# A change to a kernel

A Trainium2 kernel in raw Bass. Each change is traced through the code before it is run; then its result is given, and at the end why.

## The inputs

From the reference program:

~~~python
kernel_name = 'mk_flamingo_gated_d4_seqx_r8_b0d937'
~~~

The reference program's inputs, by name, type and shape:

~~~text
x: float32 [4, 256, 256]
ctx_1024: float32 [4, 256, 128]
g_xattn: float32 [4]
g_ffn: float32 [4]
L0_xattn_in_proj_w: float32 [256, 128]
L0_xattn_conv_w: float32 [256, 4]
L0_xattn_conv_b: float32 [256]
L0_xattn_x_proj_w: float32 [40, 256]
L0_xattn_dt_proj_w: float32 [256, 8]
L0_xattn_dt_proj_b: float32 [256]
L0_xattn_A_log: float32 [256, 16]
L0_xattn_D: float32 [256]
L0_ffn_w_gate: float32 [1024, 256]
L0_ffn_w_up: float32 [1024, 256]
L0_ffn_w_down: float32 [256, 1024]
L1_xattn_Wq: float32 [256, 2048]
L1_xattn_Wk: float32 [128, 2048]
L1_xattn_Wv: float32 [128, 2048]
L1_xattn_Wo: float32 [2048, 256]
L1_xattn_gq: float32 [128]
L1_xattn_gk: float32 [128]
L1_ffn_gate_w: float32 [16, 256]
L1_ffn_expert_gate_up: float32 [16, 352, 256]
L1_ffn_expert_down: float32 [16, 256, 176]
L1_ffn_shared_gate_up: float32 [1408, 256]
L1_ffn_shared_down: float32 [256, 704]
L1_ffn_shared_gate_vec: float32 [1, 256]
L2_xattn_Wq: float32 [128, 128]
L2_xattn_bq: float32 [128]
L2_xattn_Wk: float32 [128, 128]
L2_xattn_bk: float32 [128]
L2_ffn_W1: float32 [1024, 256]
L2_ffn_W2: float32 [256, 1024]
L2_ffn_W3: float32 [1024, 256]
L3_xattn_Wq: float32 [128, 128]
L3_xattn_bq: float32 [128]
L3_xattn_Wk: float32 [128, 128]
L3_xattn_bk: float32 [128]
L3_ffn_gate_weight: float32 [8, 256]
L3_ffn_gate_up_weights: float32 [8, 352, 256]
L3_ffn_down_weights: float32 [8, 256, 176]
L3_ffn_shared_gate_up: float32 [704, 256]
L3_ffn_shared_down: float32 [256, 352]
~~~

## The kernel

This version passes the check below. Parts that the changes do not touch are left out, as marked.

~~~python
def flamingo_kernel(nc, dram, out):
    import concourse.bass as bass
    from concourse import mybir
    from contextlib import ExitStack
    f32, bf16, f32r = mybir.dt.float32, mybir.dt.bfloat16, mybir.dt.float32r
    ALU, ACT = mybir.AluOpType, mybir.ActivationFunctionType
    AX = mybir.AxisListType.X
    P = 128
    DM, TOK, HALF = 256, 1024, 512
    NT, TH = TOK // P, HALF // P
    KC = DM // P
    NS = 16
    HEADS = 16
    HEADS2 = 2 * HEADS
    I0, I2 = 1024, 1024
    E1, F1, TOP1 = 16, 176, 4
    E3, F3, TOP3 = 8, 176, 2
    I1, I3 = 20 * F1, 10 * F3
    NJ = {1: -(-I1 // P), 2: I2 // P, 3: -(-I3 // P)}
    GU, WJ = 2 * KC * P, 2 * KC * P + DM
    J1A = 22
    MAGIC = 1.5 * 2.0 ** 23
    EPS = 1e-5
    SCALE = float(P) ** -0.5
    at = {"fixed": -(-nc.sbuf_base // 64) * 64}
    limit = nc.sbuf_usable_end
    def place(region, name, shape, dt=f32):
        size = 2 if dt == bf16 else 4
        for n in shape[1:]:
            size *= n
        size = -(-size // 64) * 64
        t = nc.alloc_sbuf_tensor_at(name, shape, dt, offset=at[region])
        at[region] += size
        assert at[region] <= limit, (name, at[region], limit)
        return t
    x = place("fixed", "x_res", [P, NT, DM])
    at["X0"] = at["fixed"]
    xn = [place("fixed", f"x_norm{h}", [P, TH, DM]) for h in range(2)]
# ... lines 39 to 41 left out
    ctxT = place("fixed", "ctx_T", [P, TOK])
# ... lines 43 to 45 left out
    small = place("fixed", "small_params", [P, 64])
# ... lines 47 to 49 left out
    ones = place("fixed", "ones", [P, P])
    tg = place("fixed", "tanh_gates", [P, 8])
    negA = place("fixed", "neg_A", [P, 2, NS])
    wabs = place("fixed", "w_abs", [P, 3])
# ... lines 54 to 84 left out
    w0raw = place("B0", "w0_raw", [P, 3, KC * I0])
# ... lines 86 to 99 left out
    m_in = place("Bm", "m_in_w", [P, DM])
    m_bc = place("Bm", "m_bc_w", [P, 2, 96])
    m_dt = place("Bm", "m_dt_w", [P, 2, 8])
    m_dtw = place("Bm", "m_dtw", [8, DM])
# ... lines 104 to 115 left out
    w_values = place("Wd", "w_abs_values", [P, KC * I0])
    wvT = place("W0", "a1_wvT", [P, HEADS // 2, P])
    sel_bc = place("W0", "sel_bc", [96, 2 * NS, P], bf16)
# ... lines 119 to 122 left out
    PT = place("W1", "a_PT", [P, 2, HALF])
# ... lines 124 to 134 left out
    AQ = KC * P + P
# ... lines 136 to 161 left out
    SOFTPLUS = [(dA[0][:, :, :], dBu[0][:, :, :], hC[0][:, :, :], dA[1][:, :, :]),
                (hst0[:, :, :], dBu[1][:, :, :], hC[1][:, :, :], zinv[:, :, :])]
    BC_PARTS = [[Bs[h][0:96, 256 * p:256 * (p + 1)].bitcast(bf16) for p in range(2)] for h in range(2)]
    c_gate, c_cw, c_cb, c_dtb, c_al, c_D, c_gq, c_gk, c_b = 0, 8, 16, 18, 20, 52, 54, 55, 56
    stack = ExitStack()
    ps = stack.enter_context(nc.psum_tensor("psum", [P, 8, 512], f32))
    psb = ps[:, :, :].bitcast(bf16)
    sems = {}
    def S(name):
        if name not in sems:
            sems[name] = stack.enter_context(nc.semaphore(name))
        return sems[name]
    LOADS = [
        ("x", x, 0, "x"), ("small", small, 0, "small"), ("ctxT", ctxT, 0, "ctx"), ("m_in", m_in, 0, "ctx"),
        ("m_bc", m_bc, 0, "ssm"), ("m_dt", m_dt, 0, "ssm"), ("m_dtw", m_dtw, 0, "ssm"), ("sel_bc", sel_bc, 0, "ssm"),
        ("ident", ident, 0, "ident"), ("w0raw", w0raw, 0, "w0"), ("wvT0", wvT, 0, "value"), ("wo0", wo, 0, "value"),
        ("identb", identb, 0, "const"), ("ctk", ctk, 0, "const"), ("had", had, 0, "const"),
        ("wk", wk, 0, "qk"), ("wq", wq, 0, "qk"),
        ("wvT1", wvT, 0.5, "value"), ("wo1", wo, 0.5, "value"),
        ("sel1", sel[1], 3, "route"), ("f1r", fr[1], 3, "route"), ("f1a", f1a, 3, "f1a"),
        ("f1b", f1b, 4, "f1b"), ("am2q", aw[0], 4, "map"), ("am2k", aw[1], 4, "map"), ("f2w", f2w, 4, "f2"),
        ("am3q", aw[2], 4, "map"), ("am3k", aw[3], 4, "map"),
        ("sel3", sel[3], 5, "route"), ("f3r", fr[3], 5, "route"), ("f3w", f3w, 5, "f3"),
    ]
    load_count = {name: (group, 16 * sum(1 for _, _, s2, g2 in LOADS if g2 == group and s2 <= step))
                  for name, _, step, group in LOADS}
    ORDER = ["M", ("F0", 0), ("F0", 1), "A1", "F"]
    POOL_STEPS = [k for k, s in enumerate(ORDER) if s in ("A1", "M")]
    def begin(eng, k):
        if k:
            eng.wait_ge(S("pe_step"), k)
            eng.wait_ge(S("act_step"), k)
            eng.wait_ge(S("dve_step"), k)
            done = sum(1 for s in POOL_STEPS if s < k)
            if done:
                eng.wait_ge(S("pool_step"), done)
    def loaded(eng, *names):
        for n in names:
            group, count = load_count[n]
            eng.wait_ge(S("ld_" + group), count)
    def chain(eng, sem):
        n = [0]
        def link(ins):
            n[0] += 1
            ins.then_inc(S(sem), 1)
            eng.wait_ge(S(sem), n[0])
        return link
    def bc(ap, shape):
        return ap.to_broadcast(shape)
    gate_col = {"M": 0, "F0": 4, "A1": 1, "F1": 5, "A2": 2, "F2": 6, "A3": 3, "F3": 7}
    ln_index = {s: i + 1 for i, s in enumerate([(b, h) for b in ("M", "F0", "A1", "F1") for h in range(2)])}
# ... lines 213 to 217 left out
    FT = [(l, h, 2 * (l - 1) + h, j) for l in (1, 2, 3) for h in range(2) for j in range(NJ[l])]
    FN = len(FT)
    FIRST = [G0[l] + h * NJ[l] for l in (1, 2, 3) for h in range(2)] + [FN]
    ROUTED = [2 * NJ[1] if 2 * NJ[1] <= g < G0[3] else g if g < 2 * NJ[1] else g - 2 * NJ[2] for g in range(FN + 1)]
    beside = {}
    def put(place_, *what):
        beside.setdefault(place_, []).append(what)
    def put_norm(p, l, h, d=1):
        put(p, "stats", (f"F{l}", h))
        put(p + d, "normalise", (f"F{l}", h))
        put(p + 2 * d + 1, "xT", l, h, 0)
        put(p + 3 * d + 1, "xT", l, h, 1)
        if l != 2:
            put(p + 4 * d + 1, "logits", l, h)
            put(p + 5 * d + 1, "route", l, h)
            put(p + 7 * d + 1, "cmbT", l, h)
    def put_attention(p, l, h, d=1):
        put(p, "residual", l - 1, h)
        put(p + d, "stats", (f"A{l}", h))
        put(p + 2 * d, "normalise", (f"A{l}", h))
        put(p + 3 * d, "aT", l, h, 0)
        put(p + 4 * d, "aT", l, h, 1)
        put(p + 5 * d, "apply", l, h, 0)
        put(p + 6 * d, "apply", l, h, 1)
        put_norm(p + 7 * d, l, h, d)
    def put_map(p, l):
        for s_ in range(14):
            put(p, "map", l, s_)
            if 2 <= s_ % 7 < 6:
                put(p + 1, "map_norm", l, s_)
                p += 2
            p += 2
# ... lines 250 to 268 left out
    VALUE_AT = [2 * v for v in range(HEADS // 2)] + [NS + 6 + v for v in range(HEADS // 2)]
    def raw_w(l, j):
        if l == 1:
            return f1a[:, j, :] if j < J1A else f1b[:, j - J1A, :]
        return (f2w if l == 2 else f3w)[:, j, :]
    block = stack.enter_context(nc.Block())
    @block.sync
    def _(sp):
        reached = 0
        for name, dst, step, group in LOADS:
            if step > reached:
# ... lines 280 to 283 left out
                elif step == 0.5:
                    sp.wait_ge(S("wvo_copied"), HEADS // 2)
                else:
                    begin(sp, step)
# ... lines 288 to 295 left out
    def _(pe):
        mm = nc.tensor.matmul
        def transpose_norm(h, s, banks=(2, 3)):
            pe.wait_ge(S("ln_done"), ln_index[s])
            for c in range(KC):
                for t in range(TH):
                    last = nc.tensor.transpose(ps[:, banks[c], t * P:(t + 1) * P], xn[h][:, t, c * P:(c + 1) * P], ident[:, :])
            last.then_inc(S("xT_psum"), 1)
        def mm3(out, wh, wl, xh, xl, start, stop, **kw):
            mm(out, wh, xh, start=start, stop=False, **kw)
            mm(out, wh, xl, start=False, stop=False, **kw)
            return mm(out, wl, xh, start=False, stop=stop, **kw)
        def ssm(k):
            loaded(pe, "ctxT", "m_in", "sel_bc")
            for h in range(2):
                for e in range(2):
                    last = mm(ps[:, 4 * h + e, :], m_in[:, e * P:(e + 1) * P], ctxT[:, h * HALF:(h + 1) * HALF], start=True, stop=True)
                last.then_inc(S("m_x"), 1)
            loaded(pe, "m_bc", "m_dt", "m_dtw")
            for h in range(2):
                pe.wait_ge(S("m_u"), h + 1)
                for e in range(2):
                    mm(ps[0:96, 2 + 4 * h, :], m_bc[:, e, :], u[h][:, e, :], start=e == 0, stop=e == 1)
                for e in range(2):
                    last = mm(ps[0:8, 3 + 4 * h, :], m_dt[:, e, :], u[h][:, e, :], start=e == 0, stop=e == 1)
                last.then_inc(S("m_dbl"), 1)
                pe.wait_ge(S("m_dts"), h + 1)
                for e in range(2):
                    last = mm(ps[:, 4 * h + e, :], m_dtw[:, e * P:(e + 1) * P], dts[:, :], start=True, stop=True)
                last.then_inc(S("m_dpre"), 1)
            pe.wait_ge(S("m_bcs"), 2)
            pe.wait_ge(S("m_xs"), 2)
            pe.wait_ge(S("wabs_part"), 1)
            pe.wait_ge(S("ones_set"), 1)
            mm(ps[:, 7, 256:259], ones[:, :], wabs[:, 0:3], start=True, stop=True).then_inc(S("wabs_sum"), 1)
            def broadcast_B(g):
                if g >= 2:
                    pe.wait_ge(S("m_Bcopy"), g - 1)
                mm(ps[:, 2 + g % 2, :], sel_bc[:, g % NS, :], bcs[g // NS][:, :], start=True, stop=True).then_inc(S("m_B"), 1)
            def output(h):
                pe.wait_ge(S("m_yz"), h + 1)
                for t in range(TH):
                    b, lb = t // 2, t % 2
                    for e in range(2):
                        last = nc.tensor.transpose(ps[:, 6 + t // 2, (t % 2) * DM + e * P:(t % 2) * DM + (e + 1) * P],
                                                   u[h][:, e, b * DM + lb * P:b * DM + (lb + 1) * P], ident[:, :])
                return last
            loaded(pe, "wvT0", "wo0")
            pe.wait_ge(S("w_scales"), 1)
            broadcast_B(0)
            broadcast_B(1)
            broadcast_B(2)
            for g in range(2 * NS + 1):
                if g + 3 < 2 * NS:
                    broadcast_B(g + 3)
                if g < 2 * NS:
                    if g >= 2:
                        pe.wait_ge(S("m_hC"), g - 1)
                    mm(ps[:, 4 + g % 2, :], sel_bc[:, NS + g % NS, :], bcs[g // NS][:, :], start=True, stop=True).then_inc(S("m_C"), 1)
                if g:
                    pe.wait_ge(S("m_hC"), g)
                    if g == NS + 1:
                        pe.wait_ge(S("m_y_read"), 1)
                    for e in range(2):
                        last = mm(ps[:, e, :], ident[:, :], hC[(g - 1) % 2][:, e, :], start=(g - 1) % NS == 0, stop=(g - 1) % NS == NS - 1)
                    last.then_inc(S("m_y"), 1)
                if g in VALUE_AT:
                    v = VALUE_AT.index(g)
                    if v == HEADS // 2:
                        loaded(pe, "wvT1", "wo1")
                        pe.wait_ge(S("m_res"), 1)
                    if v >= 2:
                        pe.wait_ge(S("wvo_copied"), v - 1)
                    mm(ps[:, 6 + v % 2, 0:DM], wvT[:, v % (HEADS // 2), :], wo[:, v % (HEADS // 2), :], start=True, stop=True).then_inc(S("wvo_psum"), 1)
                if g == NS + 2:
                    pe.wait_ge(S("wvo_copied"), HEADS // 2)
                    output(0).then_inc(S("m_out"), 1)
            pe.wait_ge(S("wvo_copied"), HEADS)
            output(1).then_inc(S("pe_step"), 1)
        def ffn0(k, h):
            loaded(pe, "identb")
            pe.wait_ge(S("q_xq"), h + 1)
            for c in range(KC):
                for t in range(TH):
                    last = nc.tensor.transpose(psb[:, 2, c * HALF + t * P:c * HALF + (t + 1) * P],
# ... lines 381 to 383 left out
            def down(t):
# ... lines 385 to 396 left out
                for j in range(I0 // P):
                    last = mm(ps[:, t % 2, 0:DM], hqT[:, j, :], w0q[2][:, j * DM:(j + 1) * DM], start=j == 0, stop=j == I0 // P - 1)
                last.then_inc(S("q_down"), 1)
                return last
            for t in range(TH):
                for n in range(2):
                    g = 2 * (h * TH + t) + n
                    for w, b0, free in ((0, 3, "q_sg"), (1, 5, "q_h")):
# ... lines 405 to 408 left out
                        for c in range(KC):
                            last = mm(ps[:, b0 + n, :], xqT[:, c, t * P:(t + 1) * P],
                                      w0q[w][:, c * I0 + n * 512:c * I0 + (n + 1) * 512], start=c == 0, stop=c == KC - 1)
                        last.then_inc(S("q_gate" if w == 0 else "q_up"), 1)
# ... lines 413 to 442 left out
            def norm_transpose(i):
                g = i
                pe.wait_ge(S("a_qsq"), g + 1)
                pe.wait_ge(S("a_ql"), g + 1)
                for t in range(TH):
                    last = mm(ps[:, 6, t:t + 1], qsq[:, t * P:(t + 1) * P], ones[:, 0:1], start=True, stop=True)
                last.then_inc(S("a_qn"), 1)
                pe.wait_ge(S("a_ktok"), g + 1)
                for t in range(TH):
                    last = nc.tensor.transpose(ps[:, 7, t * P:(t + 1) * P], ktok[:, t * P:(t + 1) * P], ident[:, :])
                last.then_inc(S("a_kt"), 1)
# ... lines 454 to 506 left out
        def use_bank7(w):
            n = bank7.index(w)
            if n:
                pe.wait_ge(S("b7_free"), n)
        def side(place_):
            for w in beside.get(place_, ()):
                kind = w[0]
                if kind == "xT" or kind == "aT":
                    _, l, h, c = w
                    use_bank7(w)
                    pe.wait_ge(S("ln_done"), ln_index[("F" if kind == "xT" else "A") + str(l), h])
                    src = xn[0 if (kind, l, h) == ("xT", 1, 0) else 1]
                    for t in range(TH):
# ... lines 520 to 567 left out
        def ffns(k):
# ... lines 569 to 583 left out
            def combine(g):
                l, h, q, j = FT[g]
                if l == 2:
                    return
                if j == 0:
                    pe.wait_ge(S("b7_free"), bank7.index(("cmbT", l, h)) + 1)
                    loaded(pe, f"sel{l}")
                if ROUTED[g]:
                    pe.wait_ge(S("f_h"), ROUTED[g])
                mm(ps[:, 6, :], sel[l][:, j, :], cmbT[h][:, :], start=True, stop=True).then_inc(S("f_cw"), 1)
            def down(g):
                l, h, q, j = FT[g]
                if j == 0 and q:
                    pe.wait_ge(S("x_added"), q)
                pe.wait_ge(S("f_wd"), g + 1)
                pe.wait_ge(S("f_hl"), g + 1)
                for t in range(TH):
                    sl = slice(t * P, (t + 1) * P)
                    last = mm3(ps[:, t // 2, (t % 2) * DM:(t % 2 + 1) * DM], hh[g % 2][:, sl], hl[g % 2][:, sl],
                               wdh[g % 3][:, :], wdl[g % 3][:, :], j == 0 and t % 2 == 0, j == NJ[l] - 1, skip_group_check=True)
                last.then_inc(S("f_down"), 1)
            side(-1)
            for g in range(FN + 2):
# ... lines 607 to 615 left out
                side(2 * g + 1)
        loaded(pe, "ident")
        for k, s in enumerate(ORDER):
            begin(pe, k)
            if s == "A1":
                attn1(k)
            elif s == "M":
                ssm(k)
            elif s == "F":
                ffns(k)
# ... lines 626 to 628 left out
    def _(act):
        A = nc.scalar.activation
        link = chain(act, "act_chain")
        def copy(out_, in_):
            return A(out_, in_, ACT.Copy)
        def norm_T(n, banks, dst):
            act.wait_ge(S("xT_psum"), n)
            for c in range(KC):
                last = copy(dst[:, c, :], ps[:, banks[c], :])
            last.then_inc(S("xT_hi"), 1)
        def ssm(k):
            for h in range(2):
# ... lines 641 to 644 left out
                last.then_inc(S("m_xcopy"), 1)
            loaded(act, "small")
            A(tg[:, :], small[:, c_gate:c_gate + 8], ACT.Tanh)
            link(A(negA[:, :, :], small[:, c_al:c_al + 32].rearrange("p (e n) -> p e n", e=2), ACT.Exp))
            link(A(negA[:, :, :], negA[:, :, :], ACT.Copy, scale=-1.0))
            for h in range(2):
                act.wait_ge(S("m_conv"), h + 1)
                for e in range(2):
                    last = A(u[h][:, e, :], dlt[h][:, e, :], ACT.Silu, bias=small[:, c_cb + e:c_cb + e + 1])
                last.then_inc(S("m_u"), 1)
            for h in range(2):
                act.wait_ge(S("m_dbl"), h + 1)
                if h:
                    act.wait_ge(S("m_dpre"), h)
                copy(dts[:, :], ps[0:8, 3 + 4 * h, :]).then_inc(S("m_dts"), 1)
                copy(BC_PARTS[h][0], ps[0:96, 2 + 4 * h, :]).then_inc(S("m_p1"), 1)
                act.wait_ge(S("m_dpre"), h + 1)
                for e in range(2):
                    last = A(dlt[h][:, e, :], ps[:, 4 * h + e, :], ACT.Identity, bias=small[:, c_dtb + e:c_dtb + e + 1])
                last.then_inc(S("m_xs"), 1)
            act.wait_ge(S("ln_done"), 2)
            for h in range(2):
                A(xn[h][:, :, :], xn[h][:, :, :], ACT.Silu).then_inc(S("m_z"), 1)
            loaded(act, "w0raw")
            for i in range(3):
                last = A(w_values[:, :], w0raw[:, i, :], ACT.Abs, accum_out=wabs[:, i:i + 1])
                if i < 2:
                    link(last)
            last.then_inc(S("wabs_part"), 1)
            for h in range(2):
                y, w, lnw, inv = SOFTPLUS[h]
                act.wait_ge(S("m_xs"), h + 1)
                link(A(y, dlt[h][:, :, :], ACT.Abs))
                A(y, y, ACT.Exp, scale=-1.0).then_inc(S("m_ex"), 1)
            for h in range(2):
                y, w, lnw, inv = SOFTPLUS[h]
                act.wait_ge(S("m_w"), h + 1)
                A(lnw, w, ACT.Ln).then_inc(S("m_ln"), 1)
            for h in range(2):
                y, w, lnw, inv = SOFTPLUS[h]
                act.wait_ge(S("m_ln"), h + 1)
                A(inv, lnw, ACT.Exp, scale=-1.0).then_inc(S("m_lnw"), 1)
            def copy_B(g):
                act.wait_ge(S("m_B"), g + 1)
                if g >= 3:
                    act.wait_ge(S("m_dBu"), g - 2)
                copy(Bs[g % 3][:, :], ps[:, 2 + g % 2, :]).then_inc(S("m_Bcopy"), 1)
            act.wait_ge(S("m_bcs"), 2)
            copy_B(0)
            copy_B(1)
            for g in range(2 * NS):
                h, n = g // NS, g % NS
                if n == 0:
                    act.wait_ge(S("m_du"), h + 1)
# ... lines 699 to 704 left out
                last.then_inc(S("m_dA"), 1)
                if g + 2 < 2 * NS:
                    copy_B(g + 2)
                if g - 2 in VALUE_AT:
                    v = VALUE_AT.index(g - 2)
                    act.wait_ge(S("wvo_psum"), v + 1)
                    copy(wvo[:, v, :], ps[:, 6 + v % 2, 0:DM]).then_inc(S("wvo_copied"), 1)
            act.wait_ge(S("w_scales"), 1)
            for i in range(3):
                A(w0raw[:, i, :], w0raw[:, i, :], ACT.Identity, scale=winv[:, i:i + 1], bias=magic[:, :]).then_inc(S("w0_round"), 1)
            copy(mask_small[:, 0:8], tg[:, :]).then_inc(S("act_step"), 1)
        def ffn0(k, h):
# ... lines 717 to 719 left out
            for t in range(TH + 1):
                g = h * TH + t
                if t < TH:
                    if g >= 2:
                        act.wait_ge(S("q_h"), 2 * (g - 1))
                    for n in range(2):
                        act.wait_ge(S("q_gate"), 2 * g + n + 1)
                        A(sg0[g % 2][:, n * 512:(n + 1) * 512], ps[:, 3 + n, :], ACT.Silu,
                          scale=qs[:, t:t + 1]).then_inc(S("q_sg"), 1)
                if t:
# ... lines 730 to 737 left out
        def attn1(k):
            copy(ch[:, :], ctxT[:, :]).then_inc(S("a_ch"), 1)
            def parts(i):
                g = i
                if i >= 2:
                    act.wait_ge(S("a_q"), g - 1)
                    act.wait_ge(S("a_w"), g - 1)
                copy(awh[i % 2][:, 0:KC * P].rearrange("p (c n) -> p c n", c=KC), wq[:, :, (i % HEADS) * P:(i % HEADS + 1) * P])
                copy(awh[i % 2][:, KC * P:AQ], wk[:, (i % HEADS) * P:(i % HEADS + 1) * P]).then_inc(S("a_wh"), 1)
            def value_parts(i):
                g = i
                if i >= 2:
                    act.wait_ge(S("a_out"), i - 1)
                copy(voh[i % 2][:, :], wvo[:, i % HEADS, :]).then_inc(S("a_voh"), 1)
            def squares(i):
                g = i
                act.wait_ge(S("a_k"), g + 1)
                if i:
                    act.wait_ge(S("a_qn"), g)
                A(ksq[:, :], ps[:, 7, :], ACT.Square).then_inc(S("a_ksq"), 1)
                act.wait_ge(S("a_q"), g + 1)
                act.wait_ge(S("a_rks"), g + 1)
                A(qsq[:, :], ps[:, 6, :], ACT.Square).then_inc(S("a_qsq"), 1)
                if i > 1:
                    act.wait_ge(S("a_s"), g - 1)
                copy(qh[i % 2][:, :], ps[:, 6, :]).then_inc(S("a_qh"), 1)
            def keys_hi(i):
                g = i
                act.wait_ge(S("a_kt"), g + 1)
                act.wait_ge(S("gqk_ready"), 1)
                A(kh[:, :], ps[:, 7, :], ACT.Copy, scale=gqk[:, :]).then_inc(S("a_kh"), 1)
            def ac_hi(i):
                g = i
                act.wait_ge(S("a_ac"), g + 1)
                if i:
                    act.wait_ge(S("a_out"), i)
                copy(ah[:, :], ps[:, 4, :]).then_inc(S("a_ah"), 1)
# ... lines 775 to 810 left out
        def bank7_put(w):
            act.wait_ge(S("b7_put"), bank7.index(w) + 1)
        def side(place_):
            for w in beside.get(place_, ()):
# ... lines 815 to 832 left out
                elif kind == "map":
                    _, l, s_ = w
                    b, s_ = s_ // 7, s_ % 7
                    if s_ < 2:
                        bank7_put(w)
                        A(aqk[s_][:, :], ps[:, 7, :], ACT.Identity,
                          bias=small[:, c_b + 2 * (l - 2) + s_:c_b + 2 * (l - 2) + s_ + 1]).then_inc(S("b7_free"), 1)
                    elif s_ < 6:
                        act.wait_ge(S("am_nb"), 8 * (l - 2) + 4 * b + s_ - 1)
                        A(aP[:, :], ps[:, 7, 0:DM], ACT.Exp, bias=am[:, 1:2], accum_out=am[:, 2:3]).then_inc(S("am_exp"), 1)
        def ffns(k):
            def gu_hi(g):
                l, h, q, j = FT[g]
                if j == 0:
                    loaded(act, {1: "f1a", 2: "f2w", 3: "f3w"}[l])
                if l == 1 and j == J1A:
                    loaded(act, "f1b")
                if g >= 2:
                    act.wait_ge(S("f_gu"), g - 1)
                copy(wgh[g % 2][:, :], raw_w(l, j)[:, 0:GU]).then_inc(S("f_wgh"), 1)
            def d_hi(g):
                l, h, q, j = FT[g]
                if l == 2 and j == 0:
                    act.wait_ge(S("w2_mixed"), 2)
                if g >= 3:
                    act.wait_ge(S("f_down"), g - 2)
                copy(wdh[g % 3][:, :], raw_w(l, j)[:, GU:WJ]).then_inc(S("f_wdh"), 1)
            def rows_hi(g):
                if FT[g][0] == 2:
                    act.wait_ge(S("f_m"), g + 1)
                else:
                    act.wait_ge(S("f_h"), ROUTED[g] + 1)
                if g >= 2:
                    act.wait_ge(S("f_down"), g - 1)
                copy(hh[g % 2][:, :], sg[g % 2][:, :]).then_inc(S("f_hh"), 1)
# ... lines 868 to 873 left out
            for g in range(FN + 1):
# ... lines 875 to 877 left out
                if g < FN:
                    act.wait_ge(S("f_gu"), g + 1)
                    if g >= 2:
                        act.wait_ge(S("f_hl"), g - 1)
                    A(sg[g % 2][:, :], ps[:, 2 + 2 * (g % 2), :], ACT.Silu).then_inc(S("f_sg"), 1)
                side(2 * g)
                if first:
# ... lines 885 to 901 left out
    def _(dve):
        V = nc.vector
        link = chain(dve, "dve_chain")
        n_tail = [0]
        def stats(h):
            n_tail[0] += 1
            for t in range(TH):
                last = V.bn_stats(bst[:, t, :], x[:, h * TH + t, :])
            link(last)
            for t in range(TH):
                last = V.bn_aggr(mv[:, t, :], bst[:, t, :])
            link(last)
            V.tensor_scalar(ve[:, :], mv[:, :, 1], EPS, None, ALU.add).then_inc(S("ln_var"), 1)
        def normalise(h, dst):
            dve.wait_ge(S("ln_rstd"), n_tail[0])
            for t in range(TH):
                last = V.tensor_scalar(dst[:, t, :], x[:, h * TH + t, :], mv[:, t, 0:1], rstd[:, t:t + 1],
                                       ALU.subtract, ALU.mult)
            last.then_inc(S("ln_done"), 1)
        def tail(h):
            stats(h)
            normalise(h, xn[h])
        def residual(s, h, bank=0):
            xv = x[:, h * TH:(h + 1) * TH, :].rearrange("p t d -> p (t d)")
            c = gate_col[s]
            link(V.scalar_tensor_tensor(xv, ps[:, bank:bank + 2, :].rearrange("p a n -> p (a n)"), tg[:, c:c + 1], xv, ALU.mult, ALU.add))
        def done(s, h, k):
            V.tensor_copy(mask_small[:, 8:9], epsc[:, :]).then_inc(S("dve_step"), 1)
            dve.wait_ge(S("act_step"), k + 1)
            tail(h)
        def x_lo(n, banks, hi, lo):
            dve.wait_ge(S("xT_hi"), n)
            for c in range(KC):
                last = V.tensor_tensor(lo[:, c, :], ps[:, banks[c], :], hi[:, c, :].bitcast(f32), ALU.subtract)
            last.then_inc(S("xT_ready"), 1)
        def quantise_weights():
            dve.wait_ge(S("wabs_sum"), 1)
            link(V.tensor_scalar(wscale[:, :], ps[:, 7, 256:259], 1.0 / (DM * I0), EPS, ALU.mult, ALU.add))
            V.reciprocal(winv[:, :], wscale[:, :]).then_inc(S("w_scales"), 1)
            dve.wait_ge(S("w_scales"), 1)
        def quantise(i):
            dve.wait_ge(S("w0_round"), i + 1)
            link(V.tensor_scalar(w0raw[:, i, :], w0raw[:, i, :], MAGIC, 1.0, ALU.subtract, ALU.min))
            V.tensor_scalar(w0q[i][:, :], w0raw[:, i, :], -1.0, None, ALU.max).then_inc(S("w0_ready"), 1)
            dve.wait_ge(S("w0_ready"), i + 1)
        def ssm(k):
            for h in range(2):
                last = V.memset(xpad[h][:, :, :, 0:3], 0.0)
            last.then_inc(S("m_pad"), 1)
            V.memset(ones[:, :], 1.0).then_inc(S("ones_set"), 1)
            V.memset(epsc[:, :], EPS)
            V.memset(magic[:, :], MAGIC)
            V.memset(mhalf[:, :], -0.5).then_inc(S("mhalf_set"), 1)
            loaded(dve, "small")
            V.tensor_scalar(gqk[:, :], small[:, c_gq:c_gq + 1], small[:, c_gk:c_gk + 1], SCALE, ALU.mult, ALU.mult).then_inc(S("gqk_ready"), 1)
            for h in range(2):
                dve.wait_ge(S("m_xcopy"), h + 1)
                other = (dA[0], dA[1])[h]
                for e in range(2):
                    for c in range(4):
                        w = small[:, c_cw + 4 * e + c:c_cw + 4 * e + c + 1]
                        src = xpad[h][:, e, :, c:c + DM]
                        dst = (other, dlt[h])[c % 2][:, e, :].rearrange("p (b l) -> p b l", b=2)
                        prev = (other, dlt[h])[(c + 1) % 2][:, e, :].rearrange("p (b l) -> p b l", b=2)
                        if c == 0:
                            link(V.tensor_scalar(dst, src, w, None, ALU.mult))
                        elif c < 3 or e == 0:
                            link(V.scalar_tensor_tensor(dst, src, w, prev, ALU.mult, ALU.add))
                        else:
                            V.scalar_tensor_tensor(dst, src, w, prev, ALU.mult, ALU.add).then_inc(S("m_conv"), 1)
            loaded(dve, "x")
            tail(0)
            tail(1)
            for h in range(2):
                r1, r2 = dBu[1][0:96, 0, :], dBu[1][0:96, 1, :]
                p1, p2 = BC_PARTS[h]
                dve.wait_ge(S("m_p1"), h + 1)
                link(V.tensor_tensor(r1, ps[0:96, 2 + 4 * h, :], p1, ALU.subtract))
                link(V.tensor_copy(p2, r1))
                link(V.tensor_tensor(r2, r1, p2, ALU.subtract))
                V.tensor_copy(bcs[h][0:32, :], p1[0:32, :])
                V.tensor_copy(bcs[h][32:64, :], p2[32:64, :])
                V.tensor_copy(bcs[h][64:96, :], r2[64:96, :]).then_inc(S("m_bcs"), 1)
                dve.wait_ge(S("m_bcs"), h + 1)
            for h in range(2):
                y, w, lnw, inv = SOFTPLUS[h]
                dve.wait_ge(S("m_ex"), h + 1)
                V.tensor_scalar(w, y, 1.0, None, ALU.add).then_inc(S("m_w"), 1)
                dve.wait_ge(S("m_w"), h + 1)
                link(V.scalar_tensor_tensor(du[h][:, :, :], w, 1.0, y, ALU.subtract, ALU.subtract))
            for h in range(2):
                y, w, lnw, inv = SOFTPLUS[h]
                dve.wait_ge(S("m_ln"), h + 1)
                link(V.scalar_tensor_tensor(dlt[h][:, :, :], dlt[h][:, :, :], 0.0, lnw, ALU.max, ALU.add))
            def delta(h):
                y, w, lnw, inv = SOFTPLUS[h]
                dve.wait_ge(S("m_lnw"), h + 1)
                link(V.tensor_tensor(du[h][:, :, :], du[h][:, :, :], inv, ALU.mult))
                link(V.tensor_tensor(dlt[h][:, :, :], dlt[h][:, :, :], du[h][:, :, :], ALU.subtract))
                if h == 0:
                    for i in range(2):
                        V.memset(dA[i][:, :, :].rearrange("p e (b l) -> p (e b) l", b=2)[:, :, 0:1], 0.0)
                V.tensor_tensor(du[h][:, :, :], dlt[h][:, :, :], u[h][:, :, :], ALU.mult).then_inc(S("m_du"), 1)
            delta(0)
            quantise_weights()
            delta(1)
            def gated(h):
                dve.wait_ge(S("m_y"), (h + 1) * NS)
                for e in range(2):
                    last = V.scalar_tensor_tensor(dlt[h][:, e, :], u[h][:, e, :], small[:, c_D + e:c_D + e + 1], ps[:, e, :], ALU.mult, ALU.add)
                last.then_inc(S("m_y_read"), 1)
                dve.wait_ge(S("m_y_read"), h + 1)
                dve.wait_ge(S("m_z"), h + 1)
                for e in range(2):
                    last = V.tensor_tensor(u[h][:, e, :].rearrange("p (b l) -> p b l", b=2), dlt[h][:, e, :].rearrange("p (b l) -> p b l", b=2),
                                           xn[h][:, :, :].rearrange("p (b e) l -> p e b l", e=2)[:, e], ALU.mult)
                last.then_inc(S("m_yz"), 1)
            flat = "p e t -> p (e t)"
            for g in range(2 * NS + 1):
                if g < 2 * NS:
                    dve.wait_ge(S("m_dA"), g + 1)
                    dve.wait_ge(S("m_dBu"), g + 1)
                    if g >= 2:
                        dve.wait_ge(S("m_hC"), g - 1)
                    V.tensor_tensor_scan(hst[g % 2][:, :, :].rearrange(flat), dA[g % 2][:, :, :].rearrange(flat),
                                         dBu[g % 2][:, :, :].rearrange(flat), 0.0, ALU.mult, ALU.add).then_inc(S("m_h"), 1)
                if g:
                    dve.wait_ge(S("m_h"), g)
                    dve.wait_ge(S("m_C"), g)
                    if g >= 3:
                        dve.wait_ge(S("m_y"), g - 2)
                    V.tensor_tensor(hC[(g - 1) % 2][:, :, :], hst[(g - 1) % 2][:, :, :], bc(ps[:, 4 + (g - 1) % 2, :].unsqueeze(1), [P, 2, HALF]),
                                    ALU.mult).then_inc(S("m_hC"), 1)
                if g == NS + 1:
                    gated(0)
                if g == NS + 4:
                    dve.wait_ge(S("m_out"), 1)
                    residual("M", 0, 6)
                    V.tensor_copy(mask_small[:, 12:13], epsc[:, :]).then_inc(S("m_res"), 1)
                if g == NS + 5:
                    stats(0)
                if g == NS + 6:
                    normalise(0, xn[0])
            gated(1)
            quantise(0)
            dve.wait_ge(S("pe_step"), k + 1)
            residual("M", 1, 6)
            done("M", 1, k)
        def ffn0(k, h):
            x_h = xn[h]
            am_, s_, r_, su = qs[:, 4:8], qs[:, 8:12], qs[:, 12:16], qs[:, 16:20]
            dve.wait_ge(S("ln_done"), ln_index[("F0", h)])
            link(V.tensor_reduce(am_, x_h[:, :, :], AX, ALU.max, apply_absolute_value=True))
            link(V.tensor_scalar(s_, am_, 1.0 / 127.0, EPS, ALU.mult, ALU.add))
            link(V.reciprocal(r_, s_))
# ... lines 1057 to 1063 left out
            def out(t):
                g = h * TH + t
                dve.wait_ge(S("q_down"), g + 1)
                xv = x[:, g, :]
                V.scalar_tensor_tensor(xv, ps[:, t % 2, 0:DM], qs[:, 20 + t:21 + t], xv, ALU.mult, ALU.add).then_inc(S("q_out"), 1)
# ... lines 1069 to 1100 left out
        def attn1(k):
            dve.wait_ge(S("a_ch"), 1)
            V.tensor_tensor(cl[:, :], ctxT[:, :], ch[:, :].bitcast(f32), ALU.subtract).then_inc(S("a_ctx"), 1)
            x_lo(1, (6, 7), xTh, xTl)
            stats(1)
            def key_norms(i):
                g = i
                dve.wait_ge(S("a_ksq"), g + 1)
                if i:
                    dve.wait_ge(S("a_rk"), g)
                V.tensor_reduce(rks[:, :], ksq[:, :].rearrange("p (t d) -> p t d", t=TH), AX, ALU.add).then_inc(S("a_rks"), 1)
            def queries_lo(i):
                g = i
                dve.wait_ge(S("a_qh"), g + 1)
                V.tensor_tensor(ql[i % 2][:, :], ps[:, 6, :], qh[i % 2][:, :].bitcast(f32), ALU.subtract).then_inc(S("a_ql"), 1)
            def keys_scaled(i):
                g = i
                dve.wait_ge(S("a_rk"), g + 1)
                if i:
                    dve.wait_ge(S("a_kt"), g)
                V.tensor_tensor(ktok[:, :].rearrange("p (t d) -> p t d", t=TH), ps[:, 7, :].rearrange("p (t d) -> p t d", t=TH),
                                bc(rk[:, :].unsqueeze(2), [P, TH, P]), ALU.mult).then_inc(S("a_ktok"), 1)
            def query_norms(i):
                g = i
                dve.wait_ge(S("a_qn"), g + 1)
                if i:
                    dve.wait_ge(S("a_rq"), g)
                V.tensor_copy(rqs[:, :], ps[:, 6, 0:TH]).then_inc(S("a_rqs"), 1)
            def keys_lo(i):
                g = i
                dve.wait_ge(S("a_kh"), g + 1)
                V.scalar_tensor_tensor(kl[:, :], ps[:, 7, :], gqk[:, :], kh[:, :].bitcast(f32), ALU.mult, ALU.subtract).then_inc(S("a_kT"), 1)
            def ac_lo(i):
                dve.wait_ge(S("a_ah"), i + 1)
                V.tensor_tensor(al[:, :], ps[:, 4, :], ah[:, :].bitcast(f32), ALU.subtract).then_inc(S("a_al"), 1)
# ... lines 1136 to 1177 left out
        def take_logits(l, h):
            e = E1 if l == 1 else E3
            nl = e + 1 if l == 1 else e
            V.tensor_copy(rl[:, :, 0:nl], ps[:, 7, 0:TH * 32].rearrange("p (t n) -> p t n", t=TH)[:, :, 0:nl]).then_inc(S("b7_free"), 1)
            dve.wait_ge(S("b7_free"), bank7.index(("logits", l, h)) + 1)
            V.memset(rp[:, :, e:24], -1.0)
            link(V.tensor_reduce(rc[:, 0, :], rl[:, :, 0:e], AX, ALU.max))
            V.tensor_tensor(rw[:, :, 0:e], rl[:, :, 0:e], bc(rc[:, 0, :].unsqueeze(2), [P, TH, e]), ALU.subtract).then_inc(S("f_shift"), 1)
# ... lines 1186 to 1213 left out
        def bank7_put(w):
            dve.wait_ge(S("b7_put"), bank7.index(w) + 1)
# ... lines 1216 to 1291 left out
            def weighted(g):
                dve.wait_ge(S("f_m"), g + 1)
                dve.wait_ge(S("f_cw"), ROUTED[g] + 1)
                V.tensor_tensor(sg[g % 2][:, :], sg[g % 2][:, :], ps[:, 6, :], ALU.mult).then_inc(S("f_h"), 1)
# ... lines 1296 to 1329 left out
    def _(pool):
        G = nc.gpsimd
        n_rstd = [0]
        def rstd_of():
            n_rstd[0] += 1
            pool.wait_ge(S("ln_var"), n_rstd[0])
            G.tensor_tensor(rstd[:, :], ve[:, :], mhalf[:, :], ALU.pow).then_inc(S("ln_rstd"), 1)
        def parts(i):
            g = i
            pool.wait_ge(S("a_wh"), g + 1)
            G.tensor_tensor(awl[i % 2][:, 0:KC * P].rearrange("p (c n) -> p c n", c=KC), wq[:, :, (i % HEADS) * P:(i % HEADS + 1) * P],
                            awh[i % 2][:, 0:KC * P].bitcast(f32).rearrange("p (c n) -> p c n", c=KC), ALU.subtract)
            G.tensor_tensor(awl[i % 2][:, KC * P:AQ], wk[:, (i % HEADS) * P:(i % HEADS + 1) * P], awh[i % 2][:, KC * P:AQ].bitcast(f32),
                            ALU.subtract).then_inc(S("a_w"), 1)
        def value_parts(i):
            pool.wait_ge(S("a_voh"), i + 1)
            G.tensor_tensor(vol[i % 2][:, :], wvo[:, i % HEADS, :], voh[i % 2][:, :].bitcast(f32), ALU.subtract).then_inc(S("a_vol"), 1)
        def norms(i):
            g = i
            pool.wait_ge(S("a_rks"), g + 1)
            if i:
                pool.wait_ge(S("a_ktok"), g)
            G.tensor_scalar(rk[:, :], rks[:, :], 1.0 / P, EPS, ALU.mult, ALU.add).then_inc(S("a_rk_var"), 1)
            pool.wait_ge(S("a_rk_var"), g + 1)
            G.tensor_tensor(rk[:, :], rk[:, :], mhalf[:, :], ALU.pow).then_inc(S("a_rk"), 1)
        def norm_q(i):
            g = i
            pool.wait_ge(S("a_rqs"), g + 1)
            if i > 1:
                pool.wait_ge(S("a_exp"), g - 1)
            G.tensor_scalar(rq[i % 2][:, :], rqs[:, :], 1.0 / P, EPS, ALU.mult, ALU.add).then_inc(S("a_rq_var"), 1)
            pool.wait_ge(S("a_rq_var"), g + 1)
            G.tensor_tensor(rq[i % 2][:, :], rq[i % 2][:, :], mhalf[:, :], ALU.pow).then_inc(S("a_rq"), 1)
        def gu_lo(g):
            l, h, q, j = FT[g]
            pool.wait_ge(S("f_wgh"), g + 1)
            G.tensor_tensor(wgl[g % 2][:, :], raw_w(l, j)[:, 0:GU], wgh[g % 2][:, :].bitcast(f32), ALU.subtract).then_inc(S("f_wg"), 1)
        def d_lo(g):
            l, h, q, j = FT[g]
            pool.wait_ge(S("f_wdh"), g + 1)
            G.tensor_tensor(wdl[g % 3][:, :], raw_w(l, j)[:, GU:WJ], wdh[g % 3][:, :].bitcast(f32), ALU.subtract).then_inc(S("f_wd"), 1)
        def router_lo(l):
            pool.wait_ge(S("r_wh"), 1 if l == 1 else 2)
            G.tensor_tensor(wrl[:, :, :], fr[l][:, :, :], wrh[:, :, :].bitcast(f32), ALU.subtract).then_inc(S("r_w"), 1)
        def side(place_):
            for w in beside.get(place_, ()):
                if w[0] == "stats":
                    rstd_of()
                elif w[0] == "router_w":
                    router_lo(3)
# ... lines 1380 to 1382 left out
        for k, s in enumerate(ORDER):
# ... lines 1384 to 1422 left out
            if s == "M":
                begin(pool, k)
                for g in range(2 * NS):
                    pool.wait_ge(S("m_Bcopy"), g + 1)
                    pool.wait_ge(S("m_du"), g // NS + 1)
                    if g >= 2:
                        pool.wait_ge(S("m_h"), g - 1)
                    G.tensor_tensor(dBu[g % 2][:, :, :], du[g // NS][:, :, :], bc(Bs[g % 3][:, :].unsqueeze(1), [P, 2, HALF]),
                                    ALU.mult).then_inc(S("m_dBu"), 1)
                    if g == NS + 5:
                        rstd_of()
                pool.wait_ge(S("m_dBu"), 2 * NS)
                G.tensor_copy(mask_small[:, 16:17], mhalf[:, 0:1]).then_inc(S("pool_step"), 1)
            if s != ("F0", 1):
                rstd_of()
    stack.close()
def kernel(**inputs):
    import numpy as np
    import ml_dtypes
# ... lines 1442 to 1445 left out
    P = 128
    def rows(w):
        return w.reshape(-1, P, w.shape[1]).transpose(1, 0, 2)
    def pad_rows(w):
        n = -(-w.shape[0] // P) * P
        return np.concatenate([w, np.zeros((n - w.shape[0], w.shape[1]), w.dtype)])
    x = f["x"].reshape(1024, 256)
    ctx = f["ctx_1024"].reshape(1024, 128)
    small = np.zeros((P, 64), np.float32)
    small[:, 0:4] = f["g_xattn"][None, :]
    small[:, 4:8] = f["g_ffn"][None, :]
    small[:, 8:16] = rows(f["L0_xattn_conv_w"]).reshape(P, 8)
    small[:, 16:18] = f["L0_xattn_conv_b"].reshape(2, P).T
    small[:, 18:20] = f["L0_xattn_dt_proj_b"].reshape(2, P).T
    small[:, 20:52] = rows(f["L0_xattn_A_log"]).reshape(P, 32)
    small[:, 52:54] = f["L0_xattn_D"].reshape(2, P).T
    for c, name in enumerate(["L1_xattn_gq", "L1_xattn_gk", "L2_xattn_bq", "L2_xattn_bk", "L3_xattn_bq", "L3_xattn_bk"]):
        small[:, 54 + c] = f[name]
    def selector(owner, width, parts, rows_=96):
        s = np.zeros((rows_, width), np.float32)
        for p in parts:
            s[p + owner, np.arange(width)] = 1.0
        return s.astype(ml_dtypes.bfloat16)
    def experts(e, fdim, shared_width):
        n = e * fdim + shared_width
        owner = np.minimum(np.arange(n) // fdim, e)
        full = -(-n // P) * P
        s = np.zeros((96, full), ml_dtypes.bfloat16)
        s[:, :n] = selector(owner, n, (0, 32, 64))
        return s.reshape(96, -1, P)
# ... lines 1476 to 1481 left out
    def tiles(gate, up, down):
        n = -(-gate.shape[0] // P)
        g, u_, d = (pad_rows(w) for w in (gate, up, down))
        gu = [w.reshape(n, P, 2, P).transpose(3, 0, 2, 1).reshape(P, n, 256) for w in (g, u_)]
        return np.concatenate(gu + [d.reshape(n, P, 256).transpose(1, 0, 2)], 2)
    def experts_and_shared(gu, shared_gu, down, shared_down):
        w, ws = gu.shape[1] // 2, shared_gu.shape[0] // 2
        gate, up = (np.concatenate([gu[:, p * w:(p + 1) * w].reshape(-1, 256), shared_gu[p * ws:(p + 1) * ws]]) for p in (0, 1))
        return tiles(gate, up, np.concatenate([down.transpose(0, 2, 1).reshape(-1, 256), shared_down.T]))
    def router(w):
        return rows(np.concatenate([w, np.zeros((32 - w.shape[0], 256), w.dtype)]).T)
# ... lines 1493 to 1515 left out
    for name, a in arrays.items():
        a = np.ascontiguousarray(a)
        given["in_" + name] = a
        t = nc.dram_tensor("in_" + name, a.shape, mybir.dt.from_np(a.dtype), kind="ExternalInput").ap()
        dram[name] = t
    out = nc.dram_tensor("out_x", (P, 8, 256), mybir.dt.float32, kind="ExternalOutput").ap()
# ... lines 1522 to 1525 left out
~~~

## The check

Each version is built for the chip and then run in the instruction-level simulator with its race detector on. The run must end, and the outputs must be finite and agree with the reference within bounds. A version can fail by a data race, a semaphore race, a deadlock, NaN or inf, wrong values, a read of memory that it has not written, or a refusal by the build. The simulator fills memory that was never written with NaN and refuses most reads of bytes that still belong to an earlier tile.

## Change 1, to the kernel above

~~~diff
--- before.py
+++ after.py
@@ -172,8 +172,9 @@
             sems[name] = stack.enter_context(nc.semaphore(name))
         return sems[name]
     LOADS = [
-        ("x", x, 0, "x"), ("small", small, 0, "small"), ("ctxT", ctxT, 0, "ctx"), ("m_in", m_in, 0, "ctx"),
-        ("m_bc", m_bc, 0, "ssm"), ("m_dt", m_dt, 0, "ssm"), ("m_dtw", m_dtw, 0, "ssm"), ("sel_bc", sel_bc, 0, "ssm"),
+        ("ctxT", ctxT, 0, "ctx"), ("m_in", m_in, 0, "ctx"), ("small", small, 0, "small"),
+        ("m_bc", m_bc, 0, "ssm"), ("m_dt", m_dt, 0, "ssm"), ("m_dtw", m_dtw, 0, "ssm"), ("x", x, 0, "x"),
+        ("sel_bc", sel_bc, 0, "sel_bc"),
         ("ident", ident, 0, "ident"), ("w0raw", w0raw, 0, "w0"), ("wvT0", wvT, 0, "value"), ("wo0", wo, 0, "value"),
         ("identb", identb, 0, "const"), ("ctk", ctk, 0, "const"), ("had", had, 0, "const"),
         ("wk", wk, 0, "qk"), ("wq", wq, 0, "qk"),
@@ -306,7 +307,7 @@
             mm(out, wh, xl, start=False, stop=False, **kw)
             return mm(out, wl, xh, start=False, stop=stop, **kw)
         def ssm(k):
-            loaded(pe, "ctxT", "m_in", "sel_bc")
+            loaded(pe, "ctxT", "m_in")
             for h in range(2):
                 for e in range(2):
                     last = mm(ps[:, 4 * h + e, :], m_in[:, e * P:(e + 1) * P], ctxT[:, h * HALF:(h + 1) * HALF], start=True, stop=True)
@@ -325,9 +326,7 @@
                 last.then_inc(S("m_dpre"), 1)
             pe.wait_ge(S("m_bcs"), 2)
             pe.wait_ge(S("m_xs"), 2)
-            pe.wait_ge(S("wabs_part"), 1)
-            pe.wait_ge(S("ones_set"), 1)
-            mm(ps[:, 7, 256:259], ones[:, :], wabs[:, 0:3], start=True, stop=True).then_inc(S("wabs_sum"), 1)
+            loaded(pe, "sel_bc")
             def broadcast_B(g):
                 if g >= 2:
                     pe.wait_ge(S("m_Bcopy"), g - 1)
@@ -341,7 +340,6 @@
                                                    u[h][:, e, b * DM + lb * P:b * DM + (lb + 1) * P], ident[:, :])
                 return last
             loaded(pe, "wvT0", "wo0")
-            pe.wait_ge(S("w_scales"), 1)
             broadcast_B(0)
             broadcast_B(1)
             broadcast_B(2)
@@ -366,7 +364,14 @@
                         pe.wait_ge(S("m_res"), 1)
                     if v >= 2:
                         pe.wait_ge(S("wvo_copied"), v - 1)
+                    if v == 3:
+                        pe.wait_ge(S("w_scales"), 1)
                     mm(ps[:, 6 + v % 2, 0:DM], wvT[:, v % (HEADS // 2), :], wo[:, v % (HEADS // 2), :], start=True, stop=True).then_inc(S("wvo_psum"), 1)
+                if g == 5:
+                    pe.wait_ge(S("wvo_copied"), 2)
+                    pe.wait_ge(S("wabs_part"), 1)
+                    pe.wait_ge(S("ones_set"), 1)
+                    mm(ps[:, 7, 256:259], ones[:, :], wabs[:, 0:3], start=True, stop=True).then_inc(S("wabs_sum"), 1)
                 if g == NS + 2:
                     pe.wait_ge(S("wvo_copied"), HEADS // 2)
                     output(0).then_inc(S("m_out"), 1)
@@ -652,25 +657,25 @@
                 for e in range(2):
                     last = A(u[h][:, e, :], dlt[h][:, e, :], ACT.Silu, bias=small[:, c_cb + e:c_cb + e + 1])
                 last.then_inc(S("m_u"), 1)
+            def sum_weights(i):
+                loaded(act, "w0raw")
+                return A(w_values[:, :], w0raw[:, i, :], ACT.Abs, accum_out=wabs[:, i:i + 1])
             for h in range(2):
                 act.wait_ge(S("m_dbl"), h + 1)
                 if h:
                     act.wait_ge(S("m_dpre"), h)
                 copy(dts[:, :], ps[0:8, 3 + 4 * h, :]).then_inc(S("m_dts"), 1)
                 copy(BC_PARTS[h][0], ps[0:96, 2 + 4 * h, :]).then_inc(S("m_p1"), 1)
+                if h:
+                    for i in range(2):
+                        act.wait_ge(S("ln_done"), i + 1)
+                        A(xn[i][:, :, :], xn[i][:, :, :], ACT.Silu).then_inc(S("m_z"), 1)
                 act.wait_ge(S("m_dpre"), h + 1)
                 for e in range(2):
                     last = A(dlt[h][:, e, :], ps[:, 4 * h + e, :], ACT.Identity, bias=small[:, c_dtb + e:c_dtb + e + 1])
                 last.then_inc(S("m_xs"), 1)
-            act.wait_ge(S("ln_done"), 2)
-            for h in range(2):
-                A(xn[h][:, :, :], xn[h][:, :, :], ACT.Silu).then_inc(S("m_z"), 1)
-            loaded(act, "w0raw")
-            for i in range(3):
-                last = A(w_values[:, :], w0raw[:, i, :], ACT.Abs, accum_out=wabs[:, i:i + 1])
-                if i < 2:
-                    link(last)
-            last.then_inc(S("wabs_part"), 1)
+                if h == 0:
+                    link(sum_weights(0))
             for h in range(2):
                 y, w, lnw, inv = SOFTPLUS[h]
                 act.wait_ge(S("m_xs"), h + 1)
@@ -684,6 +689,8 @@
                 y, w, lnw, inv = SOFTPLUS[h]
                 act.wait_ge(S("m_ln"), h + 1)
                 A(inv, lnw, ACT.Exp, scale=-1.0).then_inc(S("m_lnw"), 1)
+            link(sum_weights(1))
+            sum_weights(2).then_inc(S("wabs_part"), 1)
             def copy_B(g):
                 act.wait_ge(S("m_B"), g + 1)
                 if g >= 3:
@@ -971,7 +978,6 @@
                             V.scalar_tensor_tensor(dst, src, w, prev, ALU.mult, ALU.add).then_inc(S("m_conv"), 1)
             loaded(dve, "x")
             tail(0)
-            tail(1)
             for h in range(2):
                 r1, r2 = dBu[1][0:96, 0, :], dBu[1][0:96, 1, :]
                 p1, p2 = BC_PARTS[h]
@@ -983,6 +989,8 @@
                 V.tensor_copy(bcs[h][32:64, :], p2[32:64, :])
                 V.tensor_copy(bcs[h][64:96, :], r2[64:96, :]).then_inc(S("m_bcs"), 1)
                 dve.wait_ge(S("m_bcs"), h + 1)
+                if h == 0:
+                    tail(1)
             for h in range(2):
                 y, w, lnw, inv = SOFTPLUS[h]
                 dve.wait_ge(S("m_ex"), h + 1)
@@ -1003,7 +1011,6 @@
                         V.memset(dA[i][:, :, :].rearrange("p e (b l) -> p (e b) l", b=2)[:, :, 0:1], 0.0)
                 V.tensor_tensor(du[h][:, :, :], dlt[h][:, :, :], u[h][:, :, :], ALU.mult).then_inc(S("m_du"), 1)
             delta(0)
-            quantise_weights()
             delta(1)
             def gated(h):
                 dve.wait_ge(S("m_y"), (h + 1) * NS)
@@ -1032,6 +1039,8 @@
                         dve.wait_ge(S("m_y"), g - 2)
                     V.tensor_tensor(hC[(g - 1) % 2][:, :, :], hst[(g - 1) % 2][:, :, :], bc(ps[:, 4 + (g - 1) % 2, :].unsqueeze(1), [P, 2, HALF]),
                                     ALU.mult).then_inc(S("m_hC"), 1)
+                if g == 6:
+                    quantise_weights()
                 if g == NS + 1:
                     gated(0)
                 if g == NS + 4:
@@ -1040,7 +1049,7 @@
                     V.tensor_copy(mask_small[:, 12:13], epsc[:, :]).then_inc(S("m_res"), 1)
                 if g == NS + 5:
                     stats(0)
-                if g == NS + 6:
+                if g == NS + 8:
                     normalise(0, xn[0])
             gated(1)
             quantise(0)
@@ -1429,7 +1438,7 @@
                         pool.wait_ge(S("m_h"), g - 1)
                     G.tensor_tensor(dBu[g % 2][:, :, :], du[g // NS][:, :, :], bc(Bs[g % 3][:, :].unsqueeze(1), [P, 2, HALF]),
                                     ALU.mult).then_inc(S("m_dBu"), 1)
-                    if g == NS + 5:
+                    if g == NS + 7:
                         rstd_of()
                 pool.wait_ge(S("m_dBu"), 2 * NS)
                 G.tensor_copy(mask_small[:, 16:17], mhalf[:, 0:1]).then_inc(S("pool_step"), 1)
~~~

### Trace

1. The hunks, in order.
- `LOADS`: the order changes, and `sel_bc` moves from group "ssm" to its own group, semaphore `ld_sel_bc`.
- PE head: the `sel_bc` wait leaves the first matmuls.
- PE middle: the waits on `wabs_part` and `ones_set` and the matmul to bank 7 columns 256:259 go, and `loaded(pe, "sel_bc")` comes in.
- PE before `broadcast_B(0)`: the wait on `w_scales` goes.
- PE loop: `w_scales` is awaited at v == 3, and the bank 7 sum is issued at g == 5.
- ACT: both Silu calls on `xn` move into trip h = 1, `sum_weights(0)` follows trip h = 0, and sums 1 and 2 follow the inverse exponentials. `w_values` and `wabs` are touched.
- DVE: `tail(1)` moves after the `bcs[0]` parts. `quantise_weights` moves to g == 6. `normalise(0, xn[0])` moves to g == NS + 8.
- Pool: the in-loop `rstd_of` moves to g == NS + 7.

2. Load counts. "ssm" now has three members, so `m_bc`, `m_dt` and `m_dtw` wait for 48. "ctx" has two, so 32. "sel_bc" has one, so 16. `load_count` derives all of these from the list. Does each reader still wait for its own bytes? The first matmuls read `m_in` and `ctxT`, both in "ctx". The first read of `sel_bc` is in `broadcast_B(0)`, behind `loaded(pe, "sel_bc")`. The Trainium skill's DMA page says only the full count means the data landed, and each group here is awaited at its total for step 0. `x` is issued later, but DVE has `loaded(dve, "x")` before `tail(0)`. `small` keeps its own group and waits on both ACT and DVE. Closed.

3. Startup cycle between ACT and DVE. ACT at h = 0 waits `m_dbl` 1, copies `dts` and `BC_PARTS[0][0]` (`m_p1` = 1), waits `m_dpre` 1, raises `m_xs` to 1, then runs sum 0 under `link`. At h = 1 it waits `m_dbl` 2 and `m_dpre` 1, raises `m_p1` to 2, then waits `ln_done` 1 and 2. DVE gives `ln_done` 1 from `tail(0)`, waits `m_p1` 1, raises `m_bcs` to 1, then runs `tail(1)`. Does `tail(1)` need anything ACT has not yet done? It needs `ln_rstd` 2, from Pool after `ln_var` 2. Pool's first two `rstd_of` calls are partly in left-out lines, but their number and order are not changed. DVE's second part needs `m_p1` 2, raised before ACT's Silu. No cycle shows.

4. PE during that time. For h = 1 it waits `m_u` 2, signals `m_dbl`, waits `m_dts` 2 and signals `m_dpre` 2. ACT has raised `m_dts` before the Silu waits, so its later wait for `m_dpre` 2 is met. `gated(h)` waits `m_z` h + 1, and the two Silu calls still raise it in order 0, 1. The Silu on `xn[1]` waits `ln_done` 2, which `tail(1)` raises. Closed.

5. PSUM banks after the head. Banks 6 and 7 of trip h = 1 hold the B/C and dt products. ACT reads both and DVE reads bank 6. PE then waits `m_bcs` 2 and `m_xs` 2, so these reads are complete before any loop write. Banks 4 and 5 are covered by `m_xs` 2, and bank 2 by `m_bcs` 2. The removed `w_scales` wait covered only bank 7's sum, which is no longer there.

6. The new matmul at g = 5. `VALUE_AT` begins 0, 2, 4, 6, so v = 0 and 2 use bank 6, and v = 1 and 3 use bank 7. The last bank 7 use is v = 1 at g = 2. ACT copies it when its own g - 2 is 2, at g = 4, giving `wvo_copied` 2. PE waits for exactly 2 before the sum, so neither ACT's read nor the cleared bits meet a live value. DVE reads columns 256:259 after `wabs_sum`. The next bank 7 writer is v = 3 at g = 6, behind `wait_ge(S("w_scales"), 1)`. The reciprocal that raises it follows a linked `tensor_scalar`, so DVE's PSUM read is finished. The two-engine bank hazard that the Trainium skill's PSUM page describes is kept away.

7. Does `start=True` in bank 7 disturb the sums in banks 0 and 1? That skill page limits the clear to the output's own bank and quadrants. No effect.

8. Cycle at g = 5 and 6. PE at 5 needs `m_hC` 5, from DVE g = 5 with `m_C` 5 and `m_y` 3, both earlier on PE. `wabs_part` comes from ACT before `copy_B(0)`. `wvo_copied` 2 needs ACT g = 4: `copy_B(6)` waits `m_B` 7, issued at PE g = 3, and `m_dBu` 4. DVE g = 6 wants `m_dA` 7, `m_dBu` 7, `m_C` 6 (PE g = 5, before the sum) and `m_y` 4. B6 was copied at ACT g = 4. DVE raises `m_hC` to 6 before `quantise_weights` and then waits `wabs_sum`, for which PE needs only the above. PE g = 6 gets `m_hC` 6 and then `w_scales`. The `m_dA` waits in ACT's loop are left out; a wait on an older scan would be met. Closed for the printed waits.

9. First trips. `broadcast_B(2)` waits `m_Bcopy` 1, which ACT gives after sums 1 and 2. These need only `w0raw`. The sums share `w_values` and write three `wabs` columns. Sums 0 and 1 are linked and sum 2 raises `wabs_part`, so PE reads all three columns complete. ACT rounds `w0raw` in place only after `w_scales`, which follows all three sums.

10. Is `w_values` shared? It is 2 * 1024 * 4 = 8192 bytes in region "Wd", whose start is left out. Sum 0 now runs before `m_dpre` 2, and sums 1 and 2 run while `zinv`, `dA[1]` (the inverses), `dlt` and `du` may be live. If "Wd" lay over one of them, DVE's `delta` would race. The printed placements do not say so, and no overlap can be claimed.

11. Removed `quantise_weights` between deltas. Its waits held `delta(1)` back, but `delta(1)` has `m_lnw` 2 of its own and uses `du[1]`, `dlt[1]` and `zinv`. `delta(0)`'s last multiply touches other buffers. ACT's `winv` use is still behind `w_scales`. `magic` was set far earlier in DVE's order.

12. Tail of the loop. DVE runs `stats(0)` at g = 21 and raises `ln_var` to 3. Pool waits for it after its product 23, which needs `m_h` 22, from DVE g = 21. DVE at 22 and 23 needs `m_dBu` 23 and 24, both raised before Pool's `rstd_of`. At g = 24 DVE wants `m_dBu` 25. Pool gives that after the `rstd_of`, with `m_h` 23. Then `normalise` waits `ln_rstd` 3. No `stats` comes between, so `mv` and `rstd` match. `xn[0]` was last read by `gated(0)` at g = 17, and `m_yz` has been awaited by PE for output 0. Closed.

13. Weighing. No printed count, bank or cycle fails. The riskiest new access is the bank 7 sum amid the value products, closed by `wvo_copied` 2 in front and `w_scales` at v == 3 behind. The remaining danger is an unseen overlay of `w_values` with softplus buffers, which would appear as a race. The forecast is a pass.

Verdict before the run: it passes the check (chance of passing: 72 in 100).

### Result

The version passed the check.

## Why change 1 passed

A near version failed with a data race:

~~~text
PsumBankConflict: PSUM bank conflict (core 0): PE WRITE(psum) and the earlier Activation READ(psum) both use PSUM bank 7, partitions 0-31, and nothing orders them: the earlier instruction is Activation instruction #51 and engine PE is only synchronized with Activation instructions through #49.
Prior Instruction I-6908 : ACT Activation wait:S[wvo_psum]>=2 out=[dt.float32@a1_wvo_81_set+256:[[4096, 128], [1, 256]]] in=[dt.float32@psum_set+3584:[[4096, 128], [1, 256]], 0, 1, 0] func=ActivationFunctionType.Copy  update:S[wvo_copied]++1
[cut]
~~~

From that version to this one:

~~~diff
--- before.py
+++ after.py
@@ -365,11 +365,13 @@
                     if v >= 2:
                         pe.wait_ge(S("wvo_copied"), v - 1)
+                    if v == 3:
+                        pe.wait_ge(S("w_scales"), 1)
                     mm(ps[:, 6 + v % 2, 0:DM], wvT[:, v % (HEADS // 2), :], wo[:, v % (HEADS // 2), :], start=True, stop=True).then_inc(S("wvo_psum"), 1)
-                if g == 4:
+                if g == 5:
+                    pe.wait_ge(S("wvo_copied"), 2)
                     pe.wait_ge(S("wabs_part"), 1)
                     pe.wait_ge(S("ones_set"), 1)
                     mm(ps[:, 7, 256:259], ones[:, :], wabs[:, 0:3], start=True, stop=True).then_inc(S("wabs_sum"), 1)
                 if g == NS + 2:
-                    pe.wait_ge(S("w_scales"), 1)
                     pe.wait_ge(S("wvo_copied"), HEADS // 2)
                     output(0).then_inc(S("m_out"), 1)
~~~

The easiest place to break was bank 7 of PSUM. The moved matmul `mm(ps[:, 7, 256:259], ...)` now runs among the value products, and odd v use that bank.

Product v = 1 is issued at g = 2 and copied out by ACT, which raises `wvo_copied` to 2. At g = 5, `pe.wait_ge(S("wvo_copied"), 2)` holds the sum until that read has ended. The next bank 7 product is v = 3 at g = 6. It waits for `w_scales`, raised after DVE's linked read of columns 256:259.

The near version issued the sum at g = 4, where PE had waited only for `wvo_copied` 1, from v = 2. Its message names ACT #51, `wvo_psum>=2`, input `psum_set+3584` = 7 * 512, so this is the v = 1 copy out of bank 7. PE was synchronized only through #49.

Columns 256:259 do not overlap the copied 0:256. The rule is per bank and quadrant, as the message and the Trainium skill's PSUM page both state.

The near version also had `w_scales` only at `g == NS + 2`. A v = 3 write against DVE's read is a likely second conflict there, not run.

The trace in hindsight. Step 6 decided it: it placed v = 1 at g = 2, its copy at `wvo_copied` 2, and both guards of bank 7. Recounts agree: `ssm` 3 * 16 = 48; `copy_B(6)` needs `m_B` 7 and `m_dBu` 4; `ln_var` reaches 3 at g = 21, and Pool calls `rstd_of` after product 23, before DVE needs `m_dBu` 25. Steps 3, 8 and 10 rested partly on left-out lines: Pool's early `rstd_of` calls, ACT's waits before `m_dA`, and the start of region "Wd". The pass settles for the simulator that those give no deadlock and that `w_values` meets no unordered access; it proves nothing about the chip.

To carry over. When a small matmul is moved into a loop whose products alternate PSUM banks, find the last reader of its bank before it and the next writer after it. Check that a wait covers each one, even where the columns are disjoint.
